# A change to a kernel

A Trainium2 kernel in raw Bass. Each change is traced through the code before it is run; then its result is given, and at the end why.

## The inputs

The reference program's inputs, by name, type and shape:

~~~text
x: float32 [2, 2048, 512]
ctx_1024: float32 [2, 128, 512]
L0_xattn_Wq: float32 [512, 512]
L0_xattn_bq: float32 [512]
L0_xattn_Wk: float32 [512, 512]
L0_xattn_bk: float32 [512]
L0_xattn_Wv: float32 [512, 512]
L0_xattn_bv: float32 [512]
L0_xattn_Wo: float32 [512, 512]
L0_xattn_bo: float32 [512]
L0_ffn_router_w: float32 [16, 512]
L0_ffn_correction_bias: float32 [16]
L0_ffn_gate_w: float32 [16, 512, 128]
L0_ffn_up_w: float32 [16, 512, 128]
L0_ffn_down_w: float32 [16, 128, 512]
L0_ffn_shared_gate_w: float32 [1024, 512]
L0_ffn_shared_up_w: float32 [1024, 512]
L0_ffn_shared_down_w: float32 [512, 1024]
~~~

## The kernel

This version passes the check below. Parts that the changes do not touch are left out, as marked.

~~~python
from contextlib import ExitStack
import numpy as np
import concourse.bass as bass
from concourse import mybir
F32 = mybir.dt.float32
F16 = mybir.dt.float16
ALU = mybir.AluOpType
ACT = mybir.ActivationFunctionType
AX_X = mybir.AxisListType.X
P = 128
B, L, D = 2, 2048, 512
M = 128
TOP_K = int(2 * np.log(L))
E, H = 16, 128
GROUPS, PER_GROUP, TOP_GROUPS, TOP_E = 4, 4, 2, 4
HS = 1024
SH = HS // H
KC = D // P
S = B * L
T = S // P
# ... lines 21 to 28 left out
NP = S * TOP_E
BLOCKS = (NP + E * (P - 1)) // P
COLUMNS = BLOCKS + BLOCKS % 2
UNROLLED = 8
LOOPED = BLOCKS // UNROLLED - 1
WITH = 2
FIRST = 5
SPLIT = E // (FIRST - WITH)
# ... lines 37 to 47 left out
LAST = range(FIRST * SH, S // BLK * SH)
# ... lines 49 to 88 left out
def build(nc, x, ctxT, wk, wqT, wv, wo, biases, bo, cb, routerT, gu_w, dn_w, const, const_r, out):
    with ExitStack() as ctx:
        def sem(name):
            return ctx.enter_context(nc.semaphore(name))
        KB = 1024
        R1, R2, R3 = 48 * KB, 96 * KB, 65280
        arena = ctx.enter_context(nc.sbuf_tensor("arena", [P, (R1 + R2 + R3) // 4], F32))
        def view(offset, shape, dt=F32):
            n = int(np.prod(shape))
            v = arena[:, offset // 4:(offset + n * (2 if dt == F16 else 4)) // 4]
            if dt != F32:
                v = v.bitcast(dt)
            if len(shape) == 2:
                v = v.rearrange("p (a b) -> p a b", a=shape[0])
            elif len(shape) == 3:
                v = v.rearrange("p (a b c) -> p a b c", a=shape[0], b=shape[1])
            return v
# ... lines 106 to 110 left out
        gu_hi_s, gu_lo_s = view(0, [SH, 2 * D], F16), view(16 * KB, [SH, 2 * D], F16)
        dn_hi_s, dn_lo_s = view(32 * KB, [SH, D], F16), view(40 * KB, [SH, D], F16)
# ... lines 113 to 117 left out
        xtb_c = view(o + 80 * KB, [2, 2 * KC, BLK], F16)
        gu_hi_r, gu_lo_r = view(o, [E, 2 * D], F16), view(o + 32 * KB, [E, 2 * D], F16)
        dn_hi_r, dn_lo_r = view(o + 64 * KB, [E, D], F16), view(o + 80 * KB, [E, D], F16)
        o1 = R1 + R2
        vo = view(o1 + 10368, [B, D])
        st = [view(o1 + 14464, [BLK]), view(o1 + 16512, [BLK])]
        s_silu, s_h = view(o1, [BLK]), view(o1 + 2 * KB, [BLK])
        s_hb = view(o1 + 4 * KB, [2, 2, BLK], F16)
        scores = view(o1 + 8 * KB, [T * E])
        xtb_p = arena[:, (o1 + 10368) // 4:(o1 + 10368 + 32 * KB) // 4].bitcast(F16).rearrange(
            "p (j r) -> p j r", j=2)[:, :, 0:2 * KC * BLK].rearrange("p j (n q) -> p j n q", n=2 * KC)
        o2 = o1 + 18560
        pt = [view(o2, [PTW]), view(o1, [PTW])]
        c_sb, c_t = view(o2 + 9216, [C_T]), view(o2 + 16 * KB, [NA * P])
        hi16 = [view(o2, [TB, D], F16), view(o2 + 32 * KB, [TB, D], F16)]
        lo16 = [view(o2 + 4 * KB, [TB, D], F16), view(o + 76 * KB, [TB, D], F16)]
        biased, tmp, cnt, slot = (view(o2 + 2 * KB * i, [T * E]) for i in range(4))
        xg = view(o2, [4, 2 * D], F16)
        counted = view(o1 + 8 * KB, [COLUMNS])
        router_rows = view(o2 + 8 * KB, [2 * KC, BLK], F16)
        x1b = view(o2 + 16 * KB, [TB, D])
        row_at = [o + 80 * KB, o2 + 16 * KB]
        row_c, row_k = ([view(v + KB * i, [NA * CW]) for v in row_at] for i in range(2))
        row_l = [view(v + 2 * KB, [NA * (CW + 1)]) for v in row_at]
        bo_sb = view(o2 + 12 * KB, [D])
        o3 = o2 + 24 * KB
        xn = view(o3, [TB, D])
        g_sb = view(o3 + 8 * KB, [KC, B * M])
        stage_gu = [view(8 * KB, [2 * D]), view(44 * KB, [2 * D]), view(o + 64 * KB, [2 * D]), view(o + 70 * KB, [2 * D])]
        stage_dn = [view(36 * KB, [D]), view(38 * KB, [D]), view(o + 68 * KB, [D]), view(o + 74 * KB, [D])]
        stage_r = [view(o3, [3 * D]), view(o3 + 6 * KB, [3 * D])]
        top8 = view(o + 89 * KB, [T, 8])
        top8_at = view(o + 90 * KB, [T, 8], mybir.dt.uint32)
        top8_e = view(o + 91 * KB, [T, 8])
        picked = [view(o + 92 * KB + KB * i, [T * E], F16) for i in range(TOP_E)]
        hot_row = [view(o2 + KB * i, [TOP_E, P], F16) for i in range(4)]
# ... lines 154 to 159 stand in the diff
        ybuf = [view(o + 8 * KB * r, [TOP_E, D]) for r in range(RING)]
        old = [view(o + 8 * KB * (RING + k), [TB, D]) for k in range(FIRST)]
        x1_end = {FIRST: x1b, **{k: view(o + 8 * KB * (RING + k - 1), [TB, D]) for k in range(FIRST + 1, NB)}}
        o4 = o3 + 12 * KB
        small = view(o4, [(R1 + R2 + R3 - o4) // 4])
        at = [0]
        def little(n, dt=F32):
            words = n if dt != F16 else (n + 1) // 2
            v = small[:, at[0]:at[0] + words]
            at[0] += words
            assert at[0] <= (R1 + R2 + R3 - o4) // 4
            return v if dt == F32 else v.bitcast(dt)
        I32 = mybir.dt.int32
        blocks_e = little(COLUMNS + 8, I32)
        chosen_after = little((T + 1) * E, F16)
        chosen = chosen_after[:, E:]
        bias_sb = little(3 * KC)
        bqk = little(B)
        id16 = little(P, F16)
        early = little(2 * TB * E)
        rt32 = little(KC * E)
        rt_hi, rt_lo = (little(KC * E, F16).rearrange("p (k e) -> p k e", k=KC) for _ in range(2))
        cb_sb = little(E)
        cr_sb = little(R_END)
        tri16, ones16 = little(P, F16), little(P, F16)
        stats = little(TB * 6).rearrange("p (t s) -> p t s", t=TB)
        by_block = view(o1 + 9216, [6 * NB, TB])
# ... lines 187 to 204 left out
        pair_row = little(NP // P, F16)
        places16 = little(COLUMNS, F16)
        token_id = little(T)
        token_now = little(8, I32)
        load_e, nblk, first_a, first_b, last_blk = (early[:, E * i:E * i + E] for i in range(5))
        bank = [ctx.enter_context(nc.psum_tensor(f"bank{i}", [P, 512], F32)) for i in range(8)]
        bank16 = [bk[:, :].bitcast(F16) for bk in bank]
        pt_dram = nc.dram_tensor("pt_dram", [B, P, PTW], F32)
        g_dram = nc.dram_tensor("g_dram", [B, M + L], F32)
        xr_dram = nc.dram_tensor("xr_dram", [S, 2 * D], F16)
        x1_dram = nc.dram_tensor("x1_dram", [S, D], F32)
        x1s_dram = nc.dram_tensor("x1s_dram", [FIRST, P, TB, D], F32)
        y_dram = nc.dram_tensor("y_dram", [BLOCKS * P, D], F32)
        x_rows = x.rearrange("(q t p) d -> q p t d", t=TB, p=P)
        xr_rows = xr_dram.rearrange("(q t p) d -> q p t d", t=TB, p=P)
# ... lines 220 to 223 left out
        def only(v, i, *rest):
            v = v[(slice(None), bass.ds(i, 1)) + rest]
# ... lines 226 to 229 left out
        def item(d, i):
            d = d[bass.ds(i, 1)]
# ... lines 232 to 234 left out
        def skewed(b, start, pitch, first, end):
            return bass.AP(pt_dram, b * P * PTW + start + first, [[pitch, P], [1, end - first]])
# ... lines 237 to 255 left out
        s_xbo = sem("x_plus_bo")
        s_st = [sem("circulant_in0"), sem("circulant_in1")]
        s_at, s_x1, s_bn = sem("attention_done"), sem("x1_ready"), sem("bn_stats_done")
        s_mv, s_rstd = sem("moments_ready"), sem("rstd_ready")
        s_xn0, s_hi0, s_lo0 = sem("block0_xn2_ready"), sem("block0_hi_ready"), sem("block0_lo_ready")
        s_var2, s_std2, s_xn2 = sem("var2_ready"), sem("std2_ready"), sem("xn2_ready")
        s_hi, s_lo = sem("xn2_hi_ready"), sem("xn2_lo_ready")
        s_tp2 = sem("xn2_turned")
        s_lg, s_lgs = sem("logits_done"), sem("logits_saved")
        s_x1w = sem("x1_written")
        s_xrw = [sem("xr_written0"), sem("xr_written1")]
        s_stage = [sem(f"stage_in{i}") for i in range(4)]
        s_stage_r = [sem("routed_stage_in0"), sem("routed_stage_in1")]
        s_whi, s_wlo = sem("shared_w_hi"), sem("shared_w_lo")
        s_wrd_r = sem("routed_w_read")
        s_whi_r, s_wlo_r = sem("routed_w_hi"), sem("routed_w_lo")
        s_rt = sem("router_split")
        s_sig, s_chosen, s_rank = sem("scores_ready"), sem("chosen_ready"), sem("ranks_done")
        s_expert, s_picked = sem("block_experts_ready"), sem("picked_used")
        s_hot, s_hot_used, s_tok = sem("one_hot_ready"), sem("one_hot_used"), sem("tokens_ready")
        s_token_now = sem("tokens_copied")
        s_ids = sem("token_ids_ready")
        s_dve = sem("dve_step")
        s_xt, s_x1i = sem("xt_in"), sem("x1_in")
# ... lines 280 to 286 stand in the diff
        s_rhh, s_rhl = sem("routed_h_hi"), sem("routed_h_lo")
        s_rd, s_ye = sem("routed_down"), sem("y_saved")
        s_yw = [sem(f"y_written{r}") for r in range(4)]
        s_yg = [sem(f"y_gathered{r}") for r in range(RING)]
        s_old = [sem(f"x1s_in{k}") for k in range(FIRST)]
        s_x1e = [sem(f"x1_in_late{k}") for k in range(NB - FIRST - 1)]
        s_cmb = sem("result_added")
        s_fin = sem("last_down_done")
        s_out = sem("out_written")
        turns = []
        for k, olds in enumerate(OLD):
            turns += [(FIRST + k, m) for m in range(sum(OLD[:k]), sum(OLD[:k + 1]))]
            turns += [(FIRST + k, (FIRST + k) * TB + t) for t in range(TB)]
        of_block = [[n for n, (k, m) in enumerate(turns) if k == FIRST + b] for b in range(len(OLD))]
        def result(m):
            return old[m // TB][:, m % TB, :] if m < FIRST * TB else x1_end[m // TB][:, m % TB, :]
        block = ctx.enter_context(nc.Block())
        PARTS = ((0, 0), (0, 1), (1, 0))
# ... lines 305 to 310 stand in the diff
            engine.wait_ge(s_const, 16)
        @block.sync
        def _(sp):
            sp.dma_start(ctx_sb, ctxT).then_inc(s_kw, 16)
            sp.dma_start(wk_sb[:, 0:KC // 2, :], wk[:, 0:KC // 2, :]).then_inc(s_kw, 16)
            sp.dma_start(bias_sb, biases).then_inc(s_kw, 16)
            sp.dma_start(wk_sb[:, KC // 2:KC, :], wk[:, KC // 2:KC, :]).then_inc(s_kw2, 16)
            for q in range(NB):
                sp.dma_start(x_sb[:, TB * q:TB * q + TB, :], x_rows[q]).then_inc(s_x[q], 16)
                if q == 0:
                    sp.dma_start(wq_sb, wqT).then_inc(s_qw, 16)
                    sp.dma_start(c_sb[:, 0:C_J0], const[:, 0:C_J0]).then_inc(s_const, 16)
                if q == 3:
                    sp.dma_start(wv_sb, wv).then_inc(s_vw, 16)
                    sp.dma_start(wo_sb, wo).then_inc(s_ow, 16)
                    sp.dma_start(c_sb[:, C_J0:C_T], const[:, C_J0:C_T]).then_inc(s_tables, 16)
                    sp.dma_start(c_t, const[:, C_T:C_END]).then_inc(s_tables, 16)
                    sp.dma_start(bo_sb, bo).then_inc(s_misc, 16)
                    sp.dma_start(rt32, routerT).then_inc(s_misc, 16)
                    sp.dma_start(cb_sb, cb).then_inc(s_misc, 16)
                    sp.dma_start(cr_sb, const_r).then_inc(s_misc, 16)
            def skew_early(b):
                sp.wait_ge(s_pt_sb, 4 * b + 3)
                sp.dma_start(pt_dram[b][:, M:M + EARLY], pt[b][:, M:M + EARLY]).then_inc(s_ptw[b], 16)
# ... lines 335 to 360 left out
            def circulant(k, j):
                sp.dma_start(st[j], bass.AP(g_dram, (k // (NB // B)) * (M + L) + k % (NB // B) * BLK + 1, [[1, P], [1, BLK]])
# ... lines 363 to 374 left out
            def turned(k, dst):
                sp.wait_ge(s_xrw[k % 2], 32 * (k // 2 + 1))
                return sp.dma_start_transpose(dst, xr_dram[k * BLK:(k + 1) * BLK, :])
            def for_router(k):
                sp.wait_ge(s_lg, k)
                turned(k, router_rows).then_inc(s_tp2, 16)
            def turned_in(k, dst):
                sp.wait_ge(s_xt, 16 * k)
                turned(k, dst).then_inc(s_xt, 16)
# ... lines 384 to 388 left out
            def routed_weights(n, j):
                if not isinstance(n, int) or n >= 2:
                    sp.wait_ge(s_wlo_r, n - 1)
                sp.dma_start(stage_r[j][:, 0:2 * D], item3(gu_w, SH + n)).then_inc(s_stage_r[j], 16)
                sp.dma_start(stage_r[j][:, 2 * D:3 * D], item3(dn_w, SH + n)).then_inc(s_stage_r[j], 16)
            def item3(d, i):
                return d[bass.ds(i, 1)].rearrange("a p n -> (a p) n")
# ... lines 396 to 437 left out
                    turned_in(WITH, xtb_p[:, 0, :, :])
            sp.wait_ge(s_lo, NB - 1)
            sp.wait_ge(s_xrw[1], 16 * NB)
            for n in range(2):
                routed_weights(n, n)
            x1s_out(1)
            sp.wait_ge(s_lg, NB)
            turned_in(WITH + 1, xtb_p[:, 1, :, :])
            sp.wait_ge(s_x1sw, 16 * 2)
            sp.wait_ge(s_x1w, 16 * NB)
            x1_in(2)
            def later_turned_in(k):
                turned_in(k, xtb_p[:, (k - WITH) % 2, :, :])
            def next_x1_in(k):
                sp.wait_ge(s_x1sw, 16 * (k + 1))
                x1_in(k + 1)
            for n in range(2, E):
                routed_weights(n, n % 2)
                if n in (9, 13):
                    k = 2 if n == 9 else 3
                    x1s_out(k)
                    next_x1_in(k)
                    later_turned_in(k + 2)
# ... lines 461 to 476 stand in the diff
            sp.wait_ge(s_x1sw, 16 * FIRST)
            for r in range(4):
                sp.wait_ge(s_yw[r], written(r))
            for k in range(FIRST):
                sp.dma_start(old[k], x1s_dram[k]).then_inc(s_old[k], 16)
            for k in range(FIRST + 1, NB):
                sp.dma_start(x1_end[k], x1_rows[k]).then_inc(s_x1e[k - FIRST - 1], 16)
            def result_out(m):
                sp.dma_start(out_tiles[m], result(m)).then_inc(s_out, 16)
            for b in range(NB - FIRST):
                for n in of_block[b][:OLD[b]]:
                    sp.wait_ge(s_cmb, TOP_E * (n + 1))
                    result_out(turns[n][1])
                for t in range(TB):
                    sp.wait_ge(s_x1s, TB * (FIRST + b) + t + 1)
                    result_out((FIRST + b) * TB + t)
                if b + 2 < NB - FIRST:
                    later_turned_in(FIRST + b + 2)
            sp.wait_ge(s_out, 16 * T)
        @block.tensor
        def _(pe):
            mm, turn = nc.tensor.matmul, nc.tensor.transpose
            def project(dst, lhs, rhs):
                for k in range(KC):
                    last = mm(dst, lhs(k), rhs(k), start=(k == 0), stop=(k == KC - 1))
                last.then_inc(s_mm, 1)
            def turn_first(q):
                for p, t in enumerate(ORDER):
# ... lines 505 to 511 left out
                    for k in range(KC):
                        last = turn(bank[t][:, k * P:k * P + P], xn[:, t, k * P:k * P + P], c_sb[:, C_ID:C_ID + P])
                    last.then_inc(s_tp, 1)
            def correlate(q):
# ... lines 516 to 519 left out
                for k in range(KC):
                    last = mm(bank[4 + q % 2][:, :], g_sb[:, k, b * M:b * M + M], xnT[q % 2][:, k, :],
# ... lines 522 to 525 left out
            def skewed_sums(b, dst, tiles):
                for a in tiles:
                    mm(dst[:, 2 * a:2 * a + 2], skew_c[b][:, a * P:a * P + P], c_sb[:, C_ONES:C_ONES + 2],
                       start=True, stop=False)
                    last = mm(dst[:, 2 * a:2 * a + 2], skew_d[b][:, a * P:a * P + P],
# ... lines 531 to 541 left out
            def even_parts(b):
                pe.wait_ge(s_u_sb, 3 * (b + 1))
                e = bank[7][:, 0:2 * NA].rearrange("p (v a) -> p v a", v=2)
                mm(e, c_sb[:, C_ID:C_ID + P], sums, start=True, stop=False)
                mm(e, c_sb[:, C_J0:C_J0 + P], mirrored[:, :, 0:NA], start=False, stop=False)
                mm(e, c_sb[:, C_J1:C_J1 + P], mirrored[:, :, 1:NA + 1], start=False, stop=True).then_inc(s_ev, 1)
            def mean_correlation(b):
                pe.wait_ge(s_ev_sb, 3 * (b + 1))
                m = bank[7][0:NA, 64:64 + P]
                mm(m, even_s, c_sb[:, C_IS:C_IS + P], start=True, stop=False)
                for a in range(NA):
                    last = mm(m, even_w[:, NA - a:2 * NA - a], c_t[:, a * P:a * P + P],
                              start=False, stop=(a == NA - 1))
                last.then_inc(s_mT, 1)
            def spread_total(b, dst):
                pe.wait_ge(s_exp, b + 1)
                mm(dst, ones_row[0:1, :], total[0:1, :], start=True, stop=True).then_inc(s_total, 1)
            def attention(n, t, b):
                mm(bank[b][:, :], st[n % 2][:, t * P:t * P + P], vo[:, n // HALF, :], start=True, stop=True
                   ).then_inc(s_at, 1)
            pe.wait_ge(s_kw, 48)
            for k in range(KC):
                if k == KC // 2:
                    pe.wait_ge(s_kw2, 16)
                for c in range(KC):
                    last = mm(bank[c][:, 0:M], wk_sb[:, k, c * P:c * P + P], column(ctx_sb, k, 0),
# ... lines 568 to 571 left out
            for k in range(KC):
                last = mm(bank[7][:, 2 * M:2 * M + 1], column(kT, k, 0), bias_sb[:, k:k + 1],
# ... lines 574 to 596 left out
            for k in range(KC):
                last = mm(bank[0][:, 0:1], column(kT, k, 1), bias_sb[:, k:k + 1], start=(k == 0), stop=(k == KC - 1))
# ... lines 599 to 623 left out
            for t, b in enumerate((6, 7, 0, 1)):
# ... lines 625 to 639 left out
            for t, b in enumerate((6, 7, 0, 1)):
# ... lines 641 to 646 left out
            def logits(n, rows):
                for t in range(TB):
                    for m, (xv, wp, c) in enumerate((xv, wp, c) for xv, wp in PARTS for c in range(KC)):
                        last = mm(bank[7][:, 256 + t * E:256 + t * E + E], rows[:, xv * KC + c, t * P:t * P + P],
                                  (rt_hi, rt_lo)[wp][:, c, :], start=(m == 0), stop=(m == 3 * KC - 1))
                last.then_inc(s_lg, 1)
            def shared_half(g, half):
                k, c = g // SH, g % SH
                xt = (xtb_c if k < WITH else xtb_p)[:, k % 2, :, :]
                for n, (xv, wp, kc) in enumerate((xv, wp, kc) for xv, wp in PARTS for kc in range(KC)):
                    at = kc * 2 * H + half * H
                    last = mm(bank[half][:, :], (gu_hi_s, gu_lo_s)[wp][:, c, at:at + H], xt[:, xv * KC + kc, :],
                              start=(n == 0), stop=(n == 3 * KC - 1))
                last.then_inc((s_sg, s_su)[half], 1)
            def shared_down(g):
                c = g % SH
                pe.wait_ge(s_shl, g + 1)
                if c == 0:
                    pe.wait_ge(s_x1s, g // SH * TB)
                for t in range(TB):
                    for n, (hv, wp) in enumerate(PARTS):
                        last = mm(bank[2 + t][:, :], s_hb[:, g % 2, hv, t * P:t * P + P], (dn_hi_s, dn_lo_s)[wp][:, c, :],
                                  start=(c == 0 and n == 0), stop=(c == SH - 1 and n == 2))
                last.then_inc(s_sd, 1)
            def places():
                pe.wait_ge(s_chosen, 1)
                mm(bank[6][:, :], tri16, chosen, start=True, stop=False)
                for t in range(T - 1, 1, -1):
                    mm(bank[6][:, t * E:T * E], ones16, chosen[:, 0:(T - t) * E], start=False, stop=False,
                       skip_group_check=True)
                mm(bank[6][:, :], ones16, chosen_after[:, 0:T * E], start=False, stop=True)
                for t in range(T):
                    last = mm(bank[7][:, 0:E], ones16, chosen[:, t * E:t * E + E], start=(t == 0), stop=(t == T - 1))
                last.then_inc(s_rank, 1)
            def tokens(tiles):
                for t in range(*tiles):
                    pe.wait_ge(s_hot, t + 1)
                    for i in range(TOP_E):
                        last = mm(bank[6][:, 0:COLUMNS], hot_row[t % 4][:, i, :], hot_blk[t % 4][:, i, :],
# ... lines 686 to 692 left out
            for g in range(FIRST * SH):
                k, c = g // SH, g % SH
                if c == 0:
                    pe.wait_ge(s_xt, 16 * (k + 1))
                if g < SH:
# ... lines 698 to 727 left out
                    tokens(HOT[g - 1])
                if g:
                    shared_down(g - 1)
                if g == 1:
                    mean_correlation(1)
                if g == 4:
                    pe.wait_ge(s_lgs, 2)
                    spread_total(1, bank[7][:, 200:201])
                if g in ROUTE:
                    n = ROUTE[g]
                    pe.wait_ge(s_lgs, n)
                    if n == 1:
                        pe.wait_ge(s_mT_sb, 2)
                    if n == 2:
                        pe.wait_ge(s_inv, 2)
                    if n < 2:
                        pe.wait_ge(s_xt, 16 * (n + 1))
                        logits(n, xtb_c[:, n, :, :])
                    else:
                        pe.wait_ge(s_tp2, 16 * (n - 1))
                        logits(n, router_rows)
            def experts(at):
                return nc.values_load_multi_w_load_instructions(
# ... lines 751 to 771 stand in the diff
            def turn_h(s):
                j = s % 2
                pe.wait_ge(s_rhl, s + 1)
                if s >= 2:
                    pe.wait_ge(s_hte, s - 1)
                else:
                    pe.wait_ge(s_x1s, (FIRST - 1) * TB + j + 3)
                for v in range(2):
                    last = turn(bank16[4 + j][:, v * P:v * P + P], r_hb[:, j, v, :], id16)
                last.then_inc(s_ht, 1)
            def down(s, e):
                j = s % 2
                pe.wait_ge(s_hte, s + 1)
                if s >= 2:
                    pe.wait_ge(s_ye, s - 1)
                for n, (hv, wp) in enumerate(PARTS):
                    last = mm(bank[6 + j][:, :], r_hT[:, j, hv, :], only((dn_hi_r, dn_lo_r)[wp], e),
                              start=(n == 0), stop=(n == 2))
                last.then_inc(s_rd, 1)
            pe.wait_ge(s_whi_r, E)
            pe.wait_ge(s_wlo_r, E)
            pe.wait_ge(s_ss, FIRST * SH)
            turn_rows(0)
            pe.wait_ge(s_sh32, FIRST * SH)
            turn_rows(1)
            shared_down(FIRST * SH - 1)
            pe.wait_ge(s_expert, 1)
# ... lines 799 to 805 stand in the diff
                if s % 8 == 5 and s + 3 < BLOCKS:
                    of.update(enumerate(experts(s + 3), s + 3))
                if s < BLOCKS:
                    turn_h(s)
                if s:
                    down(s - 1, of[s - 1])
            def gate_up_at(n):
                k, c = n // SH, n % SH
                xt = xtb_p[:, (k - WITH) % 2, :, :]
                if c == 0:
                    pe.wait_ge(s_xt, 16 * (k + 1))
                for g, (s_done, s_used) in enumerate(((s_sg, s_ss), (s_su, s_sh32))):
                    pe.wait_ge(s_used, n - 1)
                    for m, (xv, wp, kc) in enumerate((xv, wp, kc) for xv, wp in PARTS for kc in range(KC)):
                        at = kc * 2 * H + g * H
                        last = mm(bank[GATE_UP[n % 2][g]][:, :], (gu_hi_s, gu_lo_s)[wp][:, c, at:at + H],
                                  xt[:, xv * KC + kc, :], start=(m == 0), stop=(m == 3 * KC - 1))
                    last.then_inc(s_done, 1)
            def down_at(n):
                k, c = n // SH, n % SH
                pe.wait_ge(s_shl, n + 1)
                if c == 0:
                    pe.wait_ge(s_x1s, k * TB)
                for t in range(TB):
                    for m, (hv, wp) in enumerate(PARTS):
                        last = mm(bank[2 + t][:, :], s_hb[:, n % 2, hv, t * P:t * P + P], (dn_hi_s, dn_lo_s)[wp][:, c, :],
                                  start=(c == 0 and m == 0), stop=(c == SH - 1 and m == 2))
                    if n == LAST[-1]:
# ... lines 834 to 840 stand in the diff
            for n in LAST:
                down_at(n)
                if n + 2 in LAST:
                    gate_up_at(n + 2)
        @block.scalar
        def _(act):
            A = nc.scalar.activation
            def save_pt(q):
                b, n = q // HALF, q % HALF
                act.wait_ge(s_pt, q + 1)
                src, bias = bank[4 + q % 2], bqk[:, b:b + 1]
                if n == 0:
                    A(pt[b][:, M + L:PTW], src[:, 0:M], ACT.Identity, bias=bias)
                if n == 3:
                    A(pt[b][:, 0:M], src[:, BLK - M:BLK], ACT.Identity, bias=bias)
                A(pt[b][:, M + n * BLK:M + (n + 1) * BLK], src[:, :], ACT.Identity, bias=bias).then_inc(s_pt_sb, 1)
            def first_std(q):
                act.wait_ge(s_var, q + 1)
                A(std8[q], var8[q], ACT.Sqrt).then_inc(s_std, 1)
            def normalise(q):
                act.wait_ge(s_nmr, q + 1)
                for t in (2, 3):
                    if q:
                        act.wait_ge(s_tp, (q - 1) * TB + TURN_AT[t] + 1)
                    A(xn[:, t, :], x_sb[:, q * TB + t, :], ACT.Identity, bias=nmr8[q][:, t:t + 1],
                      scale=rstd8[q][:, t:t + 1]).then_inc(s_xna, 1)
            def save_turned(q):
                if q >= 2:
                    act.wait_ge(s_pt, q - 1)
                for p, t in enumerate(ORDER):
# ... lines 871 to 873 left out
            def save_columns(dst, c, b, src, bias):
                if bias is None:
                    op = A(dst[:, c, b * M:b * M + M], src, ACT.Copy)
                else:
                    op = A(dst[:, c, b * M:b * M + M], src, ACT.Identity, bias=bias_sb[:, bias * KC + c:bias * KC + c + 1])
# ... lines 879 to 944 left out
            def save_logits(k):
                act.wait_ge(s_lg, k + 1)
                dst = early if k < 2 else scores
                A(dst[:, k * TB * E:k * TB * E + TB * E], bank[7][:, 256:256 + TB * E], ACT.Copy).then_inc(s_lgs, 1)
# ... lines 949 to 984 left out
            def h_hi(g):
                act.wait_ge(s_sh32, g + 1)
                if g >= 2:
                    act.wait_ge(s_sd, g - 1)
# ... lines 989 to 997 left out
            for g in range(FIRST * SH):
                if g - 1 in ROUTE:
                    save_logits(ROUTE[g - 1])
                if g == 2 * SH:
                    for src in (early, scores[:, 2 * TB * E:]):
                        at_col = 0 if src is early else 2 * TB * E
# ... lines 1004 to 1030 left out
            def silu_hi(s, n):
                j = n % 2
                act.wait_ge(s_rg, s + 1)
                if not isinstance(s, int) or s >= 2:
# ... lines 1035 to 1037 left out
                if not isinstance(s, int) or s >= 2:
                    act.wait_ge(s_ht, s - 1)
                A(r_hb[:, j, 0, :], r_h[:, j, :], ACT.Copy).then_inc(s_rhh, 1)
            def save_y(s, n, before):
                act.wait_ge(s_rd, s + 1)
                if not isinstance(before, int) or before:
# ... lines 1044 to 1046 left out
            for s in range(UNROLLED):
# ... lines 1048 to 1050 left out
            with act.Fori(1, LOOPED + 1) as i:
                for n in range(UNROLLED):
                    silu_hi(UNROLLED * i + n + 1, n + 1)
                    save_y(UNROLLED * i + n - 1, n + 7, UNROLLED // 4 * i + (n - 1) // 4)
            for s in range(UNROLLED * (LOOPED + 1), BLOCKS + 1):
                if s + 1 < BLOCKS:
# ... lines 1057 to 1066 left out
        def _(dve):
# ... lines 1068 to 1151 left out
            V.tensor_copy(id16, c_sb[:, C_ID:C_ID + P]).then_inc(s_rt, 1)
# ... lines 1153 to 1168 left out
            def x1_tile(n, t, b):
# ... lines 1170 to 1175 left out
                settled(dve)
                dve.wait_ge(s_x1, m + 1)
                V.bn_stats(stats[:, t, :], xr).then_inc(s_bn, 1)
            def x1_moments(n):
                settled(dve)
# ... lines 1181 to 1185 left out
            def second_normalise(n):
                dst, s_done = (xn, s_xn2) if n else (xn_b0, s_xn0)
# ... lines 1188 to 1197 left out
                for t in range(TB):
                    V.tensor_scalar(dst[:, t, :], x_sb[:, n * TB + t, :], mv[:, t, 0:1], rstd[:, t:t + 1],
# ... lines 1200 to 1209 left out
            def shared_sum(k):
                dve.wait_ge(s_sd, SH * (k + 1))
# ... lines 1212 to 1223 left out
            for t, b in enumerate((6, 7, 0, 1)):
# ... lines 1225 to 1232 left out
            for t, b in enumerate((6, 7, 0, 1)):
# ... lines 1234 to 1238 left out
            def chunk(g):
# ... lines 1240 to 1265 left out
                if g % SH == 0 and g:
                    shared_sum(g // SH - 1)
            for g in range(2 * SH):
# ... lines 1269 to 1271 left out
            chunk(2 * SH)
# ... lines 1273 to 1341 left out
            src, dst = first_a, first_b
            for d in (1, 2, 4, 8):
                link.start(V.tensor_copy(dst[:, 0:d], src[:, 0:d]))
                link.done(V.tensor_tensor(dst[:, d:E], src[:, d:E], src[:, 0:E - d], ALU.add))
                src, dst = dst, src
# ... lines 1347 to 1359 left out
            link.start(V.tensor_copy(row_of, pair_slot))
            link.done(V.scalar_tensor_tensor(pair_row, pair_blk, -float(P), pair_slot, ALU.mult, ALU.add))
            row3 = pair_row.rearrange("p (i t) -> p i t", i=TOP_E)
            for g, of_chunk in HOT.items():
                chunk(g)
                for t in range(*of_chunk):
                    q = t % 4
                    if t >= 4:
                        dve.wait_ge(s_hot_used, t - 3)
                    V.tensor_tensor(hot_row[q], places16[:, 0:P].unsqueeze(1).broadcast_to([P, TOP_E, P]),
                                    row3[:, :, t:t + 1].broadcast_to([P, TOP_E, P]), ALU.is_equal)
                    for e in range(TOP_E):
                        last = V.tensor_scalar(hot_blk[q][:, e, :], places16, pair_blk[:, t + e * T:t + e * T + 1],
                                               token_id[:, t:t + 1], ALU.is_equal, ALU.mult)
                    last.then_inc(s_hot, 1)
            chunk(38)
            dve.wait_ge(s_hot_used, T)
            V.tensor_scalar(token_of, bank[6][:, 0:COLUMNS], ID_MID, None, ALU.add).then_inc(s_tok, 1)
            link.done(V.memset(counted, 0.0))
            for e in range(E - 1):
                link.done(V.scalar_tensor_tensor(counted, cr_sb[:, R_BLK:R_BLK + COLUMNS], last_blk[:, e:e + 1],
                                                 counted, ALU.is_ge, ALU.add))
            link.start(V.memset(blocks_e[:, COLUMNS:COLUMNS + 8], 0))
# ... lines 1383 to 1393 stand in the diff
                dve.wait_ge(s_rs, s + 1)
                if not isinstance(s, int) or s >= 2:
                    dve.wait_ge(s_rhh, s - 1)
                    dve.wait_ge(s_rhl, s - 1)
                V.scalar_tensor_tensor(r_h[:, j, :], bank[2 + j][:, H:2 * H], 1.0 / WS, r_silu[:, j, :], ALU.mult, ALU.mult
                                       ).then_inc(s_rh, 1)
                dve.wait_ge(s_rhh, s + 1)
                V.tensor_tensor(r_hb[:, j, 1, :], r_h[:, j, :], r_hb[:, j, 0, :], ALU.subtract).then_inc(s_rhl, 1)
            def save_h(s, n):
                j = n % 2
                dve.wait_ge(s_ht, s + 1)
                if not isinstance(s, int) or s >= 2:
                    dve.wait_ge(s_rd, s - 1)
# ... lines 1407 to 1427 stand in the diff
            def combine(n):
                k, m = turns[n]
                dve.wait_ge(s_yg[n % RING], 16 * TOP_E * (n // RING + 1))
                if m < FIRST * TB:
                    dve.wait_ge(s_old[m // TB], 16)
                elif k == FIRST:
                    dve.wait_ge(s_x1i, 16 * (k + 1))
                else:
                    dve.wait_ge(s_x1e[k - FIRST - 1], 16)
                acc = result(m)
                for e in range(TOP_E):
                    if e:
                        dve.wait_ge(s_cmb, TOP_E * n + e)
                    w = pair_w[:, m + e * T:m + e * T + 1]
                    V.scalar_tensor_tensor(acc, ybuf[n % RING][:, e, :], w, acc, ALU.mult, ALU.add).then_inc(s_cmb, 1)
            def hidden_at(n):
                dve.wait_ge(s_ss, n + 1)
                dve.wait_ge(s_su, n + 1)
                dve.wait_ge(s_shh, n)
                dve.wait_ge(s_shl, n)
                V.scalar_tensor_tensor(s_h, bank[GATE_UP[n % 2][1]][:, :], 1.0 / WS, s_silu, ALU.mult, ALU.mult
                                       ).then_inc(s_sh32, 1)
                dve.wait_ge(s_shh, n + 1)
                V.tensor_tensor(s_hb[:, n % 2, 1, :], s_h, s_hb[:, n % 2, 0, :], ALU.subtract).then_inc(s_shl, 1)
            def sum_at(k):
                dve.wait_ge(s_cmb, TOP_E * (of_block[k - FIRST][-1] + 1))
                if k < NB - 1:
                    dve.wait_ge(s_sd, SH * (k + 1))
# ... lines 1456 to 1460 left out
            for n in LAST:
                k, c = n // SH, n % SH
                hidden_at(n)
                if c == 0 and k > FIRST:
                    sum_at(k - 1)
                mine = of_block[k - FIRST]
                for p in range(c * len(mine) // SH, (c + 1) * len(mine) // SH):
# ... lines 1468 to 1470 left out
        def _(pool):
# ... lines 1472 to 1499 left out
                shared_weights_in(n)
            for q in range(4, NB):
                add_bo(q)
            pool.wait_ge(s_pt, NB)
            for n in range(4, 6):
                shared_weights_in(n)
            second_norm_lo(1, 1)
            for n in range(6, SH):
                pool.wait_ge(s_wlo, n - 1)
                shared_weights_in(n)
            for n in range(2, NB):
                second_norm_lo(n, n % 2)
            def routed_weights_lo(n, j):
                pool.wait_ge(s_whi_r, n + 1)
                pool.tensor_tensor(only(gu_lo_r, n), stage_r[j][:, 0:2 * D], only(gu_hi_r, n), ALU.subtract)
                pool.tensor_tensor(only(dn_lo_r, n), stage_r[j][:, 2 * D:3 * D], only(dn_hi_r, n), ALU.subtract
                                   ).then_inc(s_wlo_r, 1)
            for first in (0, E // 2):
                if first:
                    pool.wait_ge(s_picked, 1)
                with pool.Fori(first // 2, (first + E // 2) // 2) as i:
                    for j in range(2):
                        routed_weights_lo(2 * i + j, j)
# ... lines 1523 to 1545 stand in the diff
            for n, (k, m) in enumerate(turns):
                if n >= RING:
                    pool.wait_ge(s_cmb, TOP_E * (n - RING + 1))
                for e in range(TOP_E):
                    pool.indirect_dma_start(
                        out=ybuf[n % RING][:, e, :], out_offset=None, in_=y_dram[:, :],
                        in_offset=bass.IndirectOffsetOnAxis(ap=row_of[:, e * T + m:e * T + m + 1], axis=0)
                    ).then_inc(s_yg[n % RING], 16)
def kernel(x, ctx_1024, L0_xattn_Wq, L0_xattn_bq, L0_xattn_Wk, L0_xattn_bk, L0_xattn_Wv, L0_xattn_bv,
           L0_xattn_Wo, L0_xattn_bo, L0_ffn_router_w, L0_ffn_correction_bias, L0_ffn_gate_w, L0_ffn_up_w,
           L0_ffn_down_w, L0_ffn_shared_gate_w, L0_ffn_shared_up_w, L0_ffn_shared_down_w):
    import concourse.bacc as bacc
    from concourse.bass_utils import run_bass_kernel_spmd
    def chunks(w):
        w = np.asarray(w)
        return np.ascontiguousarray(w.reshape(-1, P, w.shape[-1]).transpose(1, 0, 2))
    def columns(v):
        return np.asarray(v).reshape(-1, P).T
    def rows(v):
        return np.ascontiguousarray(np.broadcast_to(np.asarray(v)[None, :], (P, len(v))))
    ctx = np.asarray(ctx_1024)[:, ::-1, :].reshape(B * M, D)
    gate = np.concatenate([np.asarray(L0_ffn_shared_gate_w).reshape(SH, H, D).transpose(0, 2, 1),
                           np.asarray(L0_ffn_gate_w)])
    up = np.concatenate([np.asarray(L0_ffn_shared_up_w).reshape(SH, H, D).transpose(0, 2, 1),
                         np.asarray(L0_ffn_up_w)])
    gu = np.concatenate([gate, up], axis=2).reshape(SH + E, KC, P, 2 * H).transpose(0, 2, 1, 3)
    dn = np.concatenate([np.asarray(L0_ffn_shared_down_w).T.reshape(SH, H, D), np.asarray(L0_ffn_down_w)])
    const, const_r = constants()
    arrays = {
# ... lines 1575 to 1578 left out
        "biases": np.ascontiguousarray(np.concatenate(
            [columns(L0_xattn_bq), columns(L0_xattn_bk), columns(L0_xattn_bv)], axis=1)),
        "bo": rows(L0_xattn_bo), "cb": rows(L0_ffn_correction_bias),
        "routerT": np.ascontiguousarray(chunks(np.asarray(L0_ffn_router_w).T).reshape(P, KC * E)),
        "gu_w": np.ascontiguousarray(gu.reshape(SH + E, P, 2 * D)),
# ... lines 1584 to 1592 left out
~~~

## The check

Each version is built for the chip and then run in the instruction-level simulator with its race detector on. The run must end, and the outputs must be finite and agree with the reference within bounds. A version can fail by a data race, a semaphore race, a deadlock, NaN or inf, wrong values, a read of memory that it has not written, or a refusal by the build. The simulator fills memory that was never written with NaN and refuses most reads of bytes that still belong to an earlier tile.

## Change 1, to the kernel above

~~~diff
--- before.py
+++ after.py
@@ -154,6 +154,8 @@
         hot_blk = [view(o2 + 4 * KB + 2 * COLUMNS * TOP_E * i, [TOP_E, COLUMNS], F16) for i in range(3)]
         hot_blk.append(view(o1 + 8 * KB, [TOP_E, COLUMNS], F16))
         xgT = view(o3, [2, 2 * KC, P], F16)
+        xd = [xg[:, 3, :], view(o1 + 4 * KB, [2 * D], F16)]
+        xdT = [view(v, [2 * KC, P], F16) for v in (o1 + 8 * KB, o1 + 6 * KB)]
         y_sb = [view(v, [D]) for v in (o1, o3 + 4 * KB, o3 + 6 * KB, o1 + 2 * KB)]
         r_silu, r_h = view(o3 + 8 * KB, [2, P]), view(o3 + 9 * KB, [2, P])
         r_hb, r_hT = view(o3 + 10 * KB, [2, 2, H], F16), view(o3 + 11 * KB, [2, 2, P], F16)
@@ -280,7 +282,8 @@
         s_sg, s_su, s_ss, s_sh32 = sem("shared_gate"), sem("shared_up"), sem("shared_silu"), sem("shared_h32")
         s_shh, s_shl, s_sd = sem("shared_h_hi"), sem("shared_h_lo"), sem("shared_down")
         s_x1s, s_x1sw = sem("x1s_ready"), sem("x1s_written")
-        s_xg = [sem(f"rows_gathered{r}") for r in range(4)]
+        s_xg = [sem(f"rows_gathered{r}") for r in range(3)]
+        s_xd, s_dt = ([sem(f"fourth_rows_{n}{h}") for h in range(2)] for n in ("gathered", "turned"))
         s_tx, s_txe = sem("rows_turned"), sem("turned_rows_saved")
         s_rg, s_rs, s_rh = sem("routed_gate_up"), sem("routed_silu"), sem("routed_h32")
         s_ht, s_hte = sem("routed_h_turned"), sem("routed_h_turned_saved")
@@ -305,6 +308,8 @@
         GATE_UP = ((0, 1), (6, 7))
         def stage_of(n):
             return n % 2 if n < TB else 2 + n % 2
+        def on_tensor(s):
+            return 3 * (s // 4) + s % 4
         def written(r):
             return 16 * len(range(r, BLOCKS, 4))
         def settled(engine):
@@ -461,16 +466,36 @@
             def y_out(s, r):
                 sp.wait_ge(s_ye, s + 1)
                 sp.dma_start(item(y_tiles, s), y_sb[r]).then_inc(s_yw[r], 16)
+            def turn_fourth(g, h):
+                settled(sp)
+                sp.wait_ge(s_xd[h], 16 * (g // 2 + 1))
+                if g >= 2:
+                    sp.wait_ge(s_rg, 4 * g - 4)
+                sp.dma_start_transpose(xdT[h], xd[h]).then_inc(s_dt[h], 16)
+            sp.wait_ge(s_expert, 1)
+            turn_fourth(0, 0)
+            sp.wait_ge(s_sd, FIRST * SH)
+            turn_fourth(1, 1)
             for s in range(UNROLLED):
                 y_out(s, s % 4)
                 if s == 3:
                     x1s_out(FIRST - 1)
+                    turn_fourth(2, 0)
+                if s == 5:
                     later_turned_in(FIRST + 1)
                 if s == 7:
                     next_x1_in(FIRST - 1)
+                    turn_fourth(3, 1)
             with sp.Fori(1, LOOPED + 1) as i:
                 for n in range(UNROLLED):
                     y_out(UNROLLED * i + n, n % 4)
+                    if n % 4 == 3:
+                        h = n // 4
+                        gathered, used = sp.to_reg(16 * i + 32), sp.to_reg(UNROLLED * i + 4 * h + 4)
+                        settled(sp)
+                        sp.wait_ge(s_xd[h], gathered)
+                        sp.wait_ge(s_rg, used)
+                        sp.dma_start_transpose(xdT[h], xd[h]).then_inc(s_dt[h], 16)
             for s in range(UNROLLED * (LOOPED + 1), BLOCKS):
                 y_out(s, s % 4)
             sp.wait_ge(s_rd, BLOCKS)
@@ -751,21 +776,27 @@
                     blocks_e[0:1, bass.ds(at, 8)], engines=[mybir.EngineType.PE], min_val=0, max_val=E - 1,
                     skip_runtime_bounds_check_because="VectorE counts at most E - 1 experts before a block")[1]
             def turn_rows(s):
+                p = on_tensor(s)
                 pe.wait_ge(s_xg[s % 4], 16 * (s // 4 + 1))
-                if s >= 2:
-                    pe.wait_ge(s_txe, s - 1)
+                if p >= 2:
+                    pe.wait_ge(s_txe, p - 1)
                 for n in range(2 * KC):
-                    last = turn(bank16[s % 2][:, n * P:n * P + P], xg[:, s % 4, n * P:n * P + P], id16)
+                    last = turn(bank16[p % 2][:, n * P:n * P + P], xg[:, s % 4, n * P:n * P + P], id16)
                 last.then_inc(s_tx, 1)
             def gate_up(s, e):
-                j = s % 2
-                pe.wait_ge(s_txe, s + 1)
+                j, p = s % 2, on_tensor(s)
+                if s % 4 == 3:
+                    rows = xdT[s // 4 % 2]
+                    pe.wait_ge(s_dt[s // 4 % 2], 16 * (s // 8 + 1))
+                else:
+                    rows = xgT[:, p % 2, :, :]
+                    pe.wait_ge(s_txe, p + 1)
                 if s >= 2:
                     pe.wait_ge(s_rh, s - 1)
                 else:
                     pe.wait_ge(s_x1s, (FIRST - 1) * TB + j + 1)
                 for n, (xv, wp, kc) in enumerate((xv, wp, kc) for xv, wp in PARTS for kc in range(KC)):
-                    last = mm(bank[2 + j][:, 0:2 * H], xgT[:, j, xv * KC + kc, :],
+                    last = mm(bank[2 + j][:, 0:2 * H], rows[:, xv * KC + kc, :],
                               only((gu_hi_r, gu_lo_r)[wp], e, slice(kc * 2 * H, (kc + 1) * 2 * H)),
                               start=(n == 0), stop=(n == 3 * KC - 1))
                 last.then_inc(s_rg, 1)
@@ -799,7 +830,7 @@
             of = {s: e for s, e in enumerate(experts(0))}
             gate_up(0, of[0])
             for s in range(BLOCKS + 1):
-                if s + 2 < BLOCKS:
+                if s + 2 < BLOCKS and (s + 2) % 4 != 3:
                     turn_rows(s + 2)
                 if s + 1 < BLOCKS:
                     gate_up(s + 1, of[s + 1])
@@ -834,7 +865,7 @@
                         last.then_inc(s_fin, 1)
                 if n < LAST[-1]:
                     last.then_inc(s_sd, 1)
-            pe.wait_ge(s_txe, BLOCKS)
+            pe.wait_ge(s_txe, on_tensor(BLOCKS - 1) + 1)
             gate_up_at(LAST[0])
             pe.wait_ge(s_ye, BLOCKS)
             gate_up_at(LAST[1])
@@ -1383,11 +1414,11 @@
             link.done(V.tensor_copy(blocks_e[:, 0:COLUMNS], counted))
             V.engine_nop().then_inc(s_expert, 1)
             chunk(39)
-            def save_rows(s, n):
-                j = n % 2
-                dve.wait_ge(s_tx, s + 1)
-                if not isinstance(s, int) or s >= 2:
-                    dve.wait_ge(s_rg, s - 1)
+            def save_rows(s, n, p):
+                j = on_tensor(n) % 2
+                dve.wait_ge(s_tx, p + 1)
+                if not isinstance(s, int) or s >= 4 or n == 2:
+                    dve.wait_ge(s_rg, s - (1 if n % 4 == 2 else 2))
                 V.tensor_copy(xgT[:, j, :, :], bank16[j].rearrange("p (n q) -> p n q", n=2 * KC)).then_inc(s_txe, 1)
             def hidden(s, n):
                 j = n % 2
@@ -1407,21 +1438,23 @@
                 V.tensor_copy(r_hT[:, j, :, :], bank16[4 + j][:, 0:2 * P].rearrange("p (v q) -> p v q", v=2)
                               ).then_inc(s_hte, 1)
             for s in range(2):
-                save_rows(s, s)
+                save_rows(s, s, s)
             shared_sum(FIRST - 1)
             hidden(0, 0)
             for s in range(UNROLLED):
-                save_rows(s + 2, s)
+                if (s + 2) % 4 != 3:
+                    save_rows(s + 2, s + 2, on_tensor(s + 2))
                 hidden(s + 1, s + 1)
                 save_h(s, s)
             with dve.Fori(1, LOOPED + 1) as i:
                 for n in range(UNROLLED):
-                    save_rows(UNROLLED * i + n + 2, n)
+                    if (n + 2) % 4 != 3:
+                        save_rows(UNROLLED * i + n + 2, n + 2, 6 * i + on_tensor(n + 2))
                     hidden(UNROLLED * i + n + 1, n + 1)
                     save_h(UNROLLED * i + n, n)
             for s in range(UNROLLED * (LOOPED + 1), BLOCKS):
-                if s + 2 < BLOCKS:
-                    save_rows(s + 2, s)
+                if s + 2 < BLOCKS and (s + 2) % 4 != 3:
+                    save_rows(s + 2, s + 2, on_tensor(s + 2))
                 if s + 1 < BLOCKS:
                     hidden(s + 1, s + 1)
                 save_h(s, s)
@@ -1523,23 +1556,43 @@
             pool.wait_ge(s_tok, 1)
             def copy_tokens(s, r):
                 pool.tensor_copy(token_now[:, r:r + 1], token_of[:, bass.ds(s, 1)]).then_inc(s_token_now, 1)
-            def gather(s, r):
-                if not isinstance(s, int) or s >= 4:
-                    pool.wait_ge(s_tx, s - 3)
-                pool.wait_ge(s_token_now, s + 1)
-                if not isinstance(s, int) or s + 1 < BLOCKS:
-                    copy_tokens(s + 1, (r + 1) % 8)
+            def gather(s, r, at, dst, done, following):
+                pool.wait_ge(s_token_now, at + 1)
+                if following is not None:
+                    copy_tokens(following, (r + 1) % 8)
                 pool.indirect_dma_start(
-                    out=xg[:, r % 4, :], out_offset=None, in_=xr_dram[:, :],
-                    in_offset=bass.IndirectOffsetOnAxis(ap=token_now[:, r:r + 1], axis=0)).then_inc(s_xg[r % 4], 16)
-            copy_tokens(0, 0)
-            for s in range(UNROLLED):
-                gather(s, s)
+                    out=dst, out_offset=None, in_=xr_dram[:, :],
+                    in_offset=bass.IndirectOffsetOnAxis(ap=token_now[:, r:r + 1], axis=0)).then_inc(done, 16)
+            IN_EIGHT = (3, 0, 1, 2, 7, 4, 5, 6)
+            order = [s for g in range(0, BLOCKS, 4) for s in (g + 3, g, g + 1, g + 2) if s < BLOCKS]
+            def gather_known(at):
+                s = order[at]
+                if s % 4 == 3:
+                    dst, done = xd[s // 4 % 2], s_xd[s // 4 % 2]
+                    if s == 7:
+                        pool.wait_ge(s_sd, FIRST * SH)
+                    if s > 7:
+                        pool.wait_ge(s_dt[s // 4 % 2], 16 * (s // 8))
+                else:
+                    dst, done = xg[:, s % 4, :], s_xg[s % 4]
+                    if s >= 4:
+                        pool.wait_ge(s_tx, on_tensor(s) - 2)
+                gather(s, at % 8, at, dst, done, order[at + 1] if at + 1 < BLOCKS else None)
+            copy_tokens(order[0], 0)
+            for at in range(UNROLLED):
+                gather_known(at)
             with pool.Fori(1, LOOPED + 1) as i:
-                for r in range(UNROLLED):
-                    gather(UNROLLED * i + r, r)
-            for s in range(UNROLLED * (LOOPED + 1), BLOCKS):
-                gather(s, s % 8)
+                for r, n in enumerate(IN_EIGHT):
+                    if n % 4 == 3:
+                        dst, done = xd[n // 4], s_xd[n // 4]
+                        pool.wait_ge(s_dt[n // 4], 16 * i)
+                    else:
+                        dst, done = xg[:, n % 4, :], s_xg[n % 4]
+                        pool.wait_ge(s_tx, 6 * i + on_tensor(n) - 2)
+                    after = UNROLLED * i + IN_EIGHT[r + 1] if r < 7 else UNROLLED * i + UNROLLED + IN_EIGHT[0]
+                    gather(UNROLLED * i + n, r, UNROLLED * i + r, dst, done, after)
+            for at in range(UNROLLED * (LOOPED + 1), BLOCKS):
+                gather_known(at)
             for r in range(4):
                 pool.wait_ge(s_yw[r], written(r))
             pool.wait_ge(s_rd, BLOCKS)
~~~

### Trace

1. Hunks in order.
 - Views: `xd` (xg row 3, and 2 KiB at o1+4 KB); `xdT` at o1+8 KB and o1+6 KB.
 - Semaphores: `s_xg` shrinks to three; `s_xd[2]` and `s_dt[2]` are new.
 - Helper `on_tensor(s)`.
 - SP: `turn_fourth` DMA transposes, before and within the y_out loops.
 - TensorE: `turn_rows` counts by p; `gate_up` reads `xdT` when s%4==3; turn_rows is skipped for fourth blocks; the final s_txe target changes.
 - VectorE: `save_rows` takes p, with new s_rg waits.
 - Pool: gathers in the order 3,0,1,2,7,4,5,6; fourth blocks go to `xd`; waits on s_dt or s_tx; tokens by position.

2. Constants. S = 2·2048 = 4096 and NP = 16384. E·(P−1) = 2032. BLOCKS = 18416//128 = 143 (143·128 = 18304). COLUMNS = 144. LOOPED = 143//8 − 1 = 16. `Fori(1, LOOPED + 1)` runs i = 1..16, blocks 8..135, which agrees with the tails starting at 8·17 = 136. Tail blocks are 136..142.

3. Views. `xg` row 3 is 1024 fp16 = 2 KiB, as before. `xd[1]` covers o1+4..6 KB, and `xdT[1]` covers o1+6..8 KB. Both lie in `s_hb` (4 KiB at o1+4 KB). Could shared block 39 still be reading them? Pool waits `s_sd, FIRST * SH` before gathering s = 7, and SP waits for the same value before turn_fourth(1,1). s_sd 40 is the completion of shared_down(39), the last reader before these blocks. `xdT[0]` at o1+8..10 KB overlies scores, counted and hot_blk[3]; SP waits s_expert first, which follows the copy from counted. hot_blk[3] was read by tokens(), and VectorE's `dve.wait_ge(s_hot_used, T)` precedes that. The users of `by_block` are in left-out lines, so that corner stays undecided. Operand form: a 2-byte dtype, 128 partitions, an SBUF destination, issued from SP, so HWDGE; these match the Trainium skill's DMA transpose constraints.

4. TensorE counts. on_tensor: 0,1,2 → 0,1,2; 4,5,6 → 3,4,5; 8 → 6. turn_rows(4), p = 3, bank 1, waits s_txe 2, so p = 1 was saved from bank 1. Block 142 gives 3·35+2 = 107, so the final wait is 108. Tensor blocks number 143 − 35 fourths (3..139) = 108. The target is met exactly.

5. VectorE counts. save_rows(4), p = 3, slot 1, which block 1 used last. It waits s_rg 2, meaning gate_up(1) is done. save_rows(6), p = 5, slot 1, last used by s = 4; it waits s_rg 5, so gate_up(4) is done. save_rows(5), slot 0, last used by s = 2; s_rg 3 covers it. In the loop p = 6i + on_tensor(n+2): n = 6 gives on_tensor(8) = 6, block 8i+8, p = 6i+6, correct. n = 0 in the loop waits s−1, correct for slot 0 (block 8i). These close by arithmetic.

6. Pool order. `order` drops members not below 143, so its last group is 140,141,142. Length is 143. Position 8i has s = 8i+3. At i = 16, r = 7 the following block is 128+8+3 = 139 = order[136]. Tail: 139,136,137,138,140,141,142. Block 139 has 139//4 = 34, half 0.

7. token_now slots. At at = 7 Pool copies order[8]'s tokens into slot 0, which the gather of s = 3 reads. Is that gather known complete? Pool has waited s_tx 3 (block 2 turned) and s_sd 40. Neither is a wait on s_xd[0] itself; TensorE first needs s_dt[0] in gate_up(3), issued after turn_rows(2). At r = 3, for slot 4, there is likewise no wait on s_xd[1] itself. The copy comes after the DMA in Pool's order, and the Q7 cores generate the descriptors, so whether the index read is over by then depends on when it is taken. The printed lines give Pool no wait on that gather's own semaphore before the copy. It remains a possible race, not a certain one.

8. SP start. turn_fourth(0,0) needs s_xd[0] ≥ 16: position 0, s = 3, which has no wait beyond tokens. turn_fourth(1,1) needs s_xd[1] ≥ 16: position 4, s = 7, gathered after s_sd 40. turn_fourth(2,0), after y_out(3), needs s_xd[0] ≥ 32: s = 11, position 8, whose predecessors want s_tx up to 3. turn_fourth(3,1), after y_out(7), needs s_xd[1] ≥ 32: s = 15, position 12, whose predecessors want s_tx up to 6, reached by turn_rows(6). s_rg 4 and 8 are gate_up(3) and gate_up(7). No cycle forms here.

9. SP loop, middle trip i = 8. After y_out(67), h = 0: gathered = 160, the tenth gather of half 0, s = 3+72 = 75. Position 72 exists. After y_out(71), h = 1: 160 again, the tenth of half 1, s = 79. It exists, and s_rg 72 is gate_up(71), the previous reader of xdT[1]. Both waits are met.

10. SP loop, last trip i = 16. After y_out(131), h = 0: gathered = 16·16+32 = 288, the 18th gather of half 0, s = 3+8·17 = 139. It exists at position 136. After y_out(135), h = 1: `sp.wait_ge(s_xd[h], gathered)` again wants 288, the 18th gather of half 1, s = 7+8·17 = 143. Does that block exist? BLOCKS = 143, so the last block is 142, and `order` has `if s < BLOCKS`.

11. Count s_xd[1] from its only writers. gather_known(4) adds 16 for s = 7. The Pool loop's r = 4 adds 16 on each of trips 1..16, for s = 15..135. Positions 136..142 contain one fourth block, 139, which increments s_xd[0]. Total is 17·16 = 272. The semaphore is new and no other line names it, so 288 is never reached.

12. Consequence. SP stops inside trip 16, after y_out(135) is issued. y_out(136..142) follow on the same queue and are never issued. Pool later waits `s_yw[r], written(r)`: written(0) = 16·36 = 576, which needs blocks 136 and 140 written. It waits for ever, so the combining gathers and the outputs never come. No other engine can free SP: an unexecuted increment for block 143 is what it needs. The s_rg wait of 136 is satisfiable, so it is not the cause.

13. Ranking. The wait for 288 against a final 272 is certain on every schedule. The token_now reuse in step 7 comes earlier but depends on when the DMA's index read counts as finished. The forecast is a hang: SP is expected to wait for the gather of a fourth block 143 that the kernel does not have.

Verdict before the run: it deadlocks (chance of passing: 3 in 100).

### Result

The version deadlocked.

~~~text
DeadlockException: Deadlock detected!
simulate(): machine quiescent with 6 timeline(s) still parked — deadlock:
  The program has branches, so an instruction said to be still to come may never run.
  Core 0: SP is stuck at I-403 (EventSemaphore, just before kernel.py:498): fourth_rows_gathered1 (Sem210) is 272 and must be >= 288. Everything found on this core that adds to it has run; PL I-21554 (DMACopy, kernel.py:1563) is the last in program order.
  Core 0: PL is stuck at I-21649 (EventSemaphore, just before kernel.py:1603): y_written0 (Sem224) is 544 and must be >= 576. SP I-336 (DMACopy, kernel.py:468) adds 16 on each pass of its loop, and SP is stuck in that loop at I-403; 3 more instructions would add to it.
  Core 0: PE is stuck at I-23517 (FusedRegOps, just before kernel.py:819): y_saved (Sem223) is 140 and must be >= 141. ACT I-18898 (Activation, kernel.py:1076) would add 1, but ACT is stuck at it; 2 more instructions would add to it.
  Core 0: ACT is stuck at I-18898 (Activation, kernel.py:1076): y_written0 (Sem224) is 544 and must be >= 560. SP I-336 (DMACopy, kernel.py:468) adds 16 on each pass of its loop, and SP is stuck in that loop at I-403; 3 more instructions would add to it.
  Core 0: DVE is stuck at I-20702 (EventSemaphore, just before kernel.py:1481): shared_silu (Sem199) is 40 and must be >= 41. ACT I-18909 (Activation, kernel.py:1095) would add 1, but comes 7 instructions after I-18898, where ACT is stuck; 23 more instructions would add to it.
~~~

## Trying a fix

Steps 10 and 11 found it: SP's `fourth_rows_gathered1`, 272 against 288, is `s_xd[1]` on trip 16, waiting for block 143. PL and ACT wait on the y_out calls behind it. The repair must drop that turn yet keep block 139's, so SP's last trip is peeled.

~~~diff
--- before.py
+++ after.py
@@ -487,5 +487,5 @@
                     next_x1_in(FIRST - 1)
                     turn_fourth(3, 1)
-            with sp.Fori(1, LOOPED + 1) as i:
+            with sp.Fori(1, LOOPED) as i:
                 for n in range(UNROLLED):
                     y_out(UNROLLED * i + n, n % 4)
@@ -497,6 +497,8 @@
                         sp.wait_ge(s_rg, used)
                         sp.dma_start_transpose(xdT[h], xd[h]).then_inc(s_dt[h], 16)
-            for s in range(UNROLLED * (LOOPED + 1), BLOCKS):
+            for s in range(UNROLLED * LOOPED, BLOCKS):
                 y_out(s, s % 4)
+                if s % 4 == 3 and s + 8 < BLOCKS:
+                    turn_fourth(s // 4 + 2, s // 4 % 2)
             sp.wait_ge(s_rd, BLOCKS)
             sp.wait_ge(s_x1sw, 16 * FIRST)
~~~

The loop now covers blocks 8 to 127 and Python writes out 128 to 142. After block 131, `turn_fourth(34, 0)` waits for 288 on `s_xd[0]` and 132 on `s_rg`, both reached; after 135 nothing is turned. `s_dt` ends at 288 and 272, what blocks 139 and 135 need. The combining phase, hidden so far, and step 7's reuse of `token_now` remain risks, though the run went past the latter without a race report. Chance of passing: 86 in 100.

The patched version passed the check.

The run passes, so SP's count on `s_xd[1]` now closes and the combining phase runs to its end. It is a cure: the turn for block 143 is gone and every turn with a gather remains. SP has eight more blocks written out, and no wait is added. The `token_now` reuse of step 7 is unchanged and is the other place to look at. The patched version was not run on a chip.

## Why change 1 failed

The rule comes from the code: a wait can be met only by increments that the program issues. Before the change SP's loop issued only the `y_out` of its own blocks, 8 to 135, all of which exist, so ending it at `LOOPED + 1` was right. The change put a turn two groups of four ahead into the same loop without a bound such as `s + 8 < BLOCKS`.

A chip would hang too, since nothing ever adds the missing 16. That is not run, but the count settles it.

The trace in hindsight. The forecast of a hang was right. Steps 10 and 11 decided it, and the message bears both out; step 12's chain through `s_yw` is confirmed as well. Step 3 left `by_block` open because its users are in left-out lines. Step 7's doubt about reusing `token_now` rests on Pool code that the patched version keeps. The simulator accepted it, which leaves the chip's behaviour open (not run). In the original kernel, `pool.wait_ge(s_tx, s - 3)` preceded the copy into a reused slot, so the gather that read the slot had already landed.

To carry over. When a hardware loop prefetches for a later trip, compute the last trip's look-ahead index for each semaphore that it waits on and compare the wait value with the total of that semaphore's increments, especially when the block count is not a multiple of the unroll.
